# Start-up schedule of a fused spiral-convolution and MoE block: dense-weight splitting shared between the Scalar and Vector engines, and the order of the early layer-norm moments and scales

A Trainium2 kernel in raw Bass, reviewed for correctness before it was run.

## The reference

~~~python
import numpy as np
import jax
import jax.numpy as jnp
def _softmax(x, axis=-1):
    return jax.nn.softmax(x, axis=axis)
def _gelu(x):
    return jax.nn.gelu(x, approximate=True)
def _silu(x):
    return jax.nn.silu(x)
def _sigmoid(x):
    return jax.nn.sigmoid(x)
def _layernorm(x, axis=-1, eps=1e-05):
    m = jnp.mean(x, axis=axis, keepdims=True)
    v = jnp.var(x, axis=axis, keepdims=True)
    return (x - m) / jnp.sqrt(v + eps)
def _scatter_add(tgt, idx, src, axis=0):
    return tgt.at[idx].add(src)
def _segment_sum(src, seg, n):
    return jax.ops.segment_sum(src, seg, n)
kernel_name = 'mk_seq_preln_d1_jaxref_r8_c9708e'
def setup_inputs(seed: int=0):
    np.random.seed(seed)
    _w = jnp.asarray
    def _L0_attn_setup():
        import jax, jax.numpy as jnp
        import numpy as np
        B, L, D, FF = (4, 512, 128, 512)
        EPS = 1e-05
        def _layernorm(x, gamma, beta):
            mu = jnp.mean(x, axis=-1, keepdims=True)
            var = jnp.var(x, axis=-1, keepdims=True)
            return (x - mu) * jax.lax.rsqrt(var + EPS) * gamma + beta
        def _spiral_conv(x, phazor_re, phazor_im, phazor_init_re, phazor_init_im, last_conv_re, last_conv_im):
            length = x.shape[1]
            phazor_raw = phazor_re + 1j * phazor_im
            mag = jnp.abs(phazor_raw)
            phazor = phazor_raw / mag * jnp.exp(-mag)
            t = jnp.arange(length)[:, None]
            prog = jnp.power(phazor[None, :], t)
            phazor_init = phazor_init_re + 1j * phazor_init_im
            filt = prog * phazor_init[None, :]
            filt_fft = jnp.fft.fft(filt, n=2 * length, axis=0)
            x_fft = jnp.fft.fft(x.astype(jnp.complex64), n=2 * length, axis=1)
            conv = jnp.fft.ifft(filt_fft[None] * x_fft, axis=1)[:, :length]
            last_conv = last_conv_re + 1j * last_conv_im
            last_conv = jax.lax.stop_gradient(last_conv)
            conv_with_past = conv + last_conv[None, None, :] * prog[None] * phazor[None, None, :]
            return conv_with_past.real
        key = jax.random.key(seed)
        ks = jax.random.split(key, 10)
        return {'x': jax.random.normal(ks[0], (B, L, D), dtype=jnp.float32), 'ln_gamma': jnp.ones((D,), dtype=jnp.float32), 'ln_beta': jnp.zeros((D,), dtype=jnp.float32), 'phazor_re': jax.random.normal(ks[1], (D,), dtype=jnp.float32), 'phazor_im': jax.random.normal(ks[2], (D,), dtype=jnp.float32), 'phazor_init_re': jax.random.normal(ks[3], (D,), dtype=jnp.float32), 'phazor_init_im': jax.random.normal(ks[4], (D,), dtype=jnp.float32), 'last_conv_re': jax.random.normal(ks[5], (D,), dtype=jnp.float32), 'last_conv_im': jax.random.normal(ks[6], (D,), dtype=jnp.float32), 'w1': jax.random.normal(ks[7], (D, FF), dtype=jnp.float32) * 0.02, 'b1': jnp.zeros((FF,), dtype=jnp.float32), 'w2': jax.random.normal(ks[8], (FF, D), dtype=jnp.float32) * 0.02, 'b2': jnp.zeros((D,), dtype=jnp.float32)}
    _L0_attn_in = _L0_attn_setup()
    def _L0_ffn_setup():
        import jax, jax.numpy as jnp
        import numpy as np
        S, B, H, F, E, K = (256, 2, 128, 256, 8, 2)
        def _moe_forward(hidden_states, router_w, w1, b1, w2, b2):
            s, b, h = hidden_states.shape
            T = s * b
            x = hidden_states.reshape(T, h)
            logits = jnp.einsum('th,eh->te', x, router_w)
            topk_logits, topk_idx = jax.lax.top_k(logits, K)
            probs = jax.nn.softmax(topk_logits, axis=-1)
            combine = jnp.zeros((T, E), dtype=x.dtype)
            combine = combine.at[jnp.arange(T)[:, None], topk_idx].add(probs.astype(x.dtype))
            hmid = jnp.einsum('th,efh->etf', x, w1) + b1[:, None, :]
            hmid = jax.nn.gelu(hmid, approximate=False)
            y = jnp.einsum('etf,ehf->eth', hmid, w2) + b2[:, None, :]
            out = jnp.einsum('eth,te->th', y, combine)
            return out.reshape(s, b, h)
        key = jax.random.key(seed)
        ks = jax.random.split(key, 6)
        std = 0.02
        return {'hidden_states': jax.random.normal(ks[0], (S, B, H), dtype=jnp.float32), 'router_w': jax.random.normal(ks[1], (E, H), dtype=jnp.float32) * std, 'w1': jax.random.normal(ks[2], (E, F, H), dtype=jnp.float32) * (1.0 / np.sqrt(H)), 'b1': jnp.zeros((E, F), dtype=jnp.float32), 'w2': jax.random.normal(ks[3], (E, H, F), dtype=jnp.float32) * (1.0 / np.sqrt(F)), 'b2': jnp.zeros((E, H), dtype=jnp.float32)}
    _L0_ffn_in = _L0_ffn_setup()
    _d = {'L0_attn_x': _L0_attn_in['x'], 'L0_attn_ln_gamma': _L0_attn_in['ln_gamma'], 'L0_attn_ln_beta': _L0_attn_in['ln_beta'], 'L0_attn_phazor_re': _L0_attn_in['phazor_re'], 'L0_attn_phazor_im': _L0_attn_in['phazor_im'], 'L0_attn_phazor_init_re': _L0_attn_in['phazor_init_re'], 'L0_attn_phazor_init_im': _L0_attn_in['phazor_init_im'], 'L0_attn_last_conv_re': _L0_attn_in['last_conv_re'], 'L0_attn_last_conv_im': _L0_attn_in['last_conv_im'], 'L0_attn_w1': _L0_attn_in['w1'], 'L0_attn_b1': _L0_attn_in['b1'], 'L0_attn_w2': _L0_attn_in['w2'], 'L0_attn_b2': _L0_attn_in['b2'], 'L0_ffn_router_w': _L0_ffn_in['router_w'], 'L0_ffn_w1': _L0_ffn_in['w1'], 'L0_ffn_b1': _L0_ffn_in['b1'], 'L0_ffn_w2': _L0_ffn_in['w2'], 'L0_ffn_b2': _L0_ffn_in['b2']}
    _x0 = _d['L0_attn_x']
    _d['L0_attn_x'] = jax.random.normal(jax.random.fold_in(jax.random.key(seed), 1), (8, 1024, 128), dtype=_x0.dtype)
    del _x0
    return _d
def reference(L0_attn_x, L0_attn_ln_gamma, L0_attn_ln_beta, L0_attn_phazor_re, L0_attn_phazor_im, L0_attn_phazor_init_re, L0_attn_phazor_init_im, L0_attn_last_conv_re, L0_attn_last_conv_im, L0_attn_w1, L0_attn_b1, L0_attn_w2, L0_attn_b2, L0_ffn_router_w, L0_ffn_w1, L0_ffn_b1, L0_ffn_w2, L0_ffn_b2):
    def _L0_attn_ref(x, ln_gamma, ln_beta, phazor_re, phazor_im, phazor_init_re, phazor_init_im, last_conv_re, last_conv_im, w1, b1, w2, b2):
        import jax, jax.numpy as jnp
        import numpy as np
        B, L, D, FF = (4, 512, 128, 512)
        EPS = 1e-05
        def _layernorm(x, gamma, beta):
            mu = jnp.mean(x, axis=-1, keepdims=True)
            var = jnp.var(x, axis=-1, keepdims=True)
            return (x - mu) * jax.lax.rsqrt(var + EPS) * gamma + beta
        def _spiral_conv(x, phazor_re, phazor_im, phazor_init_re, phazor_init_im, last_conv_re, last_conv_im):
            length = x.shape[1]
            phazor_raw = phazor_re + 1j * phazor_im
            mag = jnp.abs(phazor_raw)
            phazor = phazor_raw / mag * jnp.exp(-mag)
            t = jnp.arange(length)[:, None]
            prog = jnp.power(phazor[None, :], t)
            phazor_init = phazor_init_re + 1j * phazor_init_im
            filt = prog * phazor_init[None, :]
            filt_fft = jnp.fft.fft(filt, n=2 * length, axis=0)
            x_fft = jnp.fft.fft(x.astype(jnp.complex64), n=2 * length, axis=1)
            conv = jnp.fft.ifft(filt_fft[None] * x_fft, axis=1)[:, :length]
            last_conv = last_conv_re + 1j * last_conv_im
            last_conv = jax.lax.stop_gradient(last_conv)
            conv_with_past = conv + last_conv[None, None, :] * prog[None] * phazor[None, None, :]
            return conv_with_past.real
        h = _layernorm(x, ln_gamma, ln_beta)
        h = _spiral_conv(h, phazor_re, phazor_im, phazor_init_re, phazor_init_im, last_conv_re, last_conv_im)
        x1 = h + x
        h = _layernorm(x1, ln_gamma, ln_beta)
        h = jax.nn.silu(h @ w1 + b1) @ w2 + b2
        return h + x1
    def _L0_ffn_ref(hidden_states, router_w, w1, b1, w2, b2):
        import jax, jax.numpy as jnp
        import numpy as np
        S, B, H, F, E, K = (256, 2, 128, 256, 8, 2)
        def _moe_forward(hidden_states, router_w, w1, b1, w2, b2):
            s, b, h = hidden_states.shape
            T = s * b
            x = hidden_states.reshape(T, h)
            logits = jnp.einsum('th,eh->te', x, router_w)
            topk_logits, topk_idx = jax.lax.top_k(logits, K)
            probs = jax.nn.softmax(topk_logits, axis=-1)
            combine = jnp.zeros((T, E), dtype=x.dtype)
            combine = combine.at[jnp.arange(T)[:, None], topk_idx].add(probs.astype(x.dtype))
            hmid = jnp.einsum('th,efh->etf', x, w1) + b1[:, None, :]
            hmid = jax.nn.gelu(hmid, approximate=False)
            y = jnp.einsum('etf,ehf->eth', hmid, w2) + b2[:, None, :]
            out = jnp.einsum('eth,te->th', y, combine)
            return out.reshape(s, b, h)
        return _moe_forward(hidden_states, router_w, w1, b1, w2, b2)
    x = L0_attn_x
    x = x + _L0_attn_ref(_layernorm(x, axis=-1), L0_attn_ln_gamma, L0_attn_ln_beta, L0_attn_phazor_re, L0_attn_phazor_im, L0_attn_phazor_init_re, L0_attn_phazor_init_im, L0_attn_last_conv_re, L0_attn_last_conv_im, L0_attn_w1, L0_attn_b1, L0_attn_w2, L0_attn_b2)
    x = x + _L0_ffn_ref(_layernorm(x, axis=-1), L0_ffn_router_w, L0_ffn_w1, L0_ffn_b1, L0_ffn_w2, L0_ffn_b2)
    return x
_drawn_inputs = setup_inputs
def setup_inputs(seed=0):
    import zlib
    import numpy as np
    out = dict(_drawn_inputs(seed))
    spreads = {'L0_attn_ln_gamma': (1.0, 0.2),
     'L0_attn_ln_beta': (0.0, 0.1),
     'L0_attn_b1': (0.0, 0.334),
     'L0_attn_b2': (0.0, 0.1),
     'L0_ffn_b1': (0.0, 0.386),
     'L0_ffn_b2': (0.0, 0.269)}
    factors = {'L0_attn_last_conv_re': 5.383, 'L0_attn_last_conv_im': 8.0}
    for name, (base, spread) in spreads.items():
        noise = np.random.default_rng([zlib.crc32(name.encode()), seed]).standard_normal(out[name].shape)
        drawn = base * np.exp(spread * noise) if base else spread * noise
        out[name] = jnp.asarray(drawn.astype(out[name].dtype))
    for name, factor in factors.items():
        out[name] = (out[name] * factor).astype(out[name].dtype)
    return out
~~~

## The kernel before

This version passed the check below.

Parts that the change does not touch are left out, as marked.

~~~python
import concourse.bass as bass
from concourse import mybir
from contextlib import ExitStack
BATCHES, LENGTH, D = 8, 1024, 128
FF = 512
EXPERTS, EF = 8, 256
TILE = 128
TPB = LENGTH // TILE
TILES = BATCHES * TPB
HALF = 512
FC = FF // 128
EC = EF // 128
EPS = 1e-5
(GAMMA, BETA, P_RE, P_IM, INIT_RE, INIT_IM, LAST_RE, LAST_IM) = range(8)
B1 = 8
MB1 = B1 + FC
MB2 = MB1 + EXPERTS * EC
COLS = MB2 + EXPERTS
EXP_HALVINGS = 7
EXP_DEGREE = 10
EXP_LARGEST = 104.0
LARGE = 3.0e38
STEP = 32
POWERS = 10
SPARE = 8
def block_moe_kernel(nc, x, cols, w1, w2, b2, router, mw1, mw2, out):
    f32 = mybir.dt.float32
    f32r = mybir.dt.float32r
    ALU = mybir.AluOpType
    ACT = mybir.ActivationFunctionType
    AX = mybir.AxisListType.X
# ... lines 32 to 34 left out
    with ctx:
        def sb(name, shape, dt=f32):
            return ctx.enter_context(nc.sbuf_tensor(name, shape, dt))
        def sem(name):
            return ctx.enter_context(nc.semaphore(name))
        resid = sb("resid", [128, TILES, D])
        par = sb("par", [128, COLS])
        w1_hi = sb("w1_hi", [128, FF], f32r)
        w1_lo = sb("w1_lo", [128, FF], f32r)
        w2_sb = sb("w2_sb", [128, FC, D])
        b1_all = sb("b1_all", [128, FC])
        b2_hi_lo = sb("b2_hi_lo", [2, HALF], f32r)
        ones = sb("ones", [2, 128], f32r)
        mw1_hi = sb("mw1_hi", [128, EXPERTS * EF], f32r)
# ... lines 49 to 53 left out
        router_lo = sb("router_lo", [128, 128], f32r)
        ident = sb("ident", [128, 128])
        rank = sb("rank", [128, 1, EXPERTS])
        hid_hi = [[sb(f"hid_hi{c}{q}", [128, LENGTH], f32r) for q in range(2)] for c in range(EC)]
        hid_lo = [[sb(f"hid_lo{c}{q}", [128, LENGTH], f32r) for q in range(2)] for c in range(EC)]
        h_hi, h_lo = hid_hi[0][0], hid_lo[0][0]
        xm_hi = [sb(f"xm_hi{q}", [128, LENGTH], f32r) for q in range(2)]
        xm_lo = [sb(f"xm_lo{q}", [128, LENGTH], f32r) for q in range(2)]
        work = sb("work", [128, 20, LENGTH])
        def slot(k):
            return work[:, k, :]
        def tiled(ap):
            return ap.rearrange("p (j d) -> p j d", d=D)
        in_re, in_im, out_re, out_im = slot(0), slot(1), slot(2), slot(3)
        hn, xn = tiled(slot(4)), tiled(slot(5))
        u, vr, vi = slot(6), slot(7), slot(8)
        x1, h2 = tiled(slot(9)), tiled(slot(10))
        silu = [slot(11), slot(12)]
        mw1_sb = work[:, 13:15, :].rearrange("p a b -> p (a b)")
        mw2_sb = work[:, 15:17, :].rearrange("p a b -> p (a b)")
        b2_rows, b2_lo = work[0:2, 18, 0:HALF], work[0:2, 18, HALF:LENGTH]
        b2_hi = xm_hi[0][0:2, 0:HALF]
        w1_sb, w1_g = work[:, 17, 0:FF], work[:, 17, FF:2 * FF]
        weight = [slot(e) for e in range(EXPERTS)]
        xm = tiled(slot(8))
        total = [slot(9), slot(10)]
        part = [slot(11), slot(12)]
        hid = [[slot(13), slot(14)], [slot(15), slot(16)]]
        result = tiled(slot(17))
        logit_t = work[0:EXPERTS, 18, :]
        comb_t = work[0:EXPERTS, 19, :]
        cst = sb("cst", [128, 32])
        ecs = sb("ecs", [128, 8])
        yk = sb("yk", [128, EXP_DEGREE])
        zz = sb("zz", [128, POWERS, 2])
        sq = sb("sq", [128, 4])
        low_high = sb("low_high", [128, 2, 2, STEP])
        prod = sb("prod", [128, 4, 2, STEP])
        stats0 = sb("stats0", [128, TPB, 6])
        stats1 = sb("stats1", [128, TPB, 6])
        stats2 = sb("stats2", [128, TPB, 6])
        mom0 = sb("mom0", [128, TPB, 2])
        mom1 = sb("mom1", [128, TPB, 2])
        mom2 = sb("mom2", [128, TPB, 2])
# ... lines 98 to 112 left out
        logits = sb("logits", [128, TPB, EXPERTS])
        first = sb("first", [128, TPB, EXPERTS])
        second = sb("second", [128, TPB, EXPERTS])
        scored = sb("scored", [128, TPB, EXPERTS])
        comb = sb("comb", [128, TPB, EXPERTS])
# ... lines 118 to 123 left out
        comb_dram = nc.dram_tensor("comb_weights", (BATCHES, EXPERTS, LENGTH), f32, kind="Internal").ap()
        def pair(name):
            return ctx.enter_context(nc.psum_tensor(name, [128, LENGTH], f32))
        turn_p = pair("turn_p")
        up_p = [pair("up_p0"), pair("up_p1")]
        down_p = pair("down_p")
        s_par = sem("params_loaded")
        s_w = sem("weights_loaded")
        s_mw = sem("expert_weights_loaded")
        s_x = sem("x_loaded")
        s_cd = sem("comb_weights_stored")
        s_cb = [sem(f"comb_weights_spread{e}") for e in range(EXPERTS)]
        s_store = sem("block_stored")
        s_pc = sem("pool_const_order")
        s_vc = sem("vector_const_order")
        s_ident = sem("identity_ready")
        s_mag = sem("magnitude_ready")
        s_decay = sem("decay_ready")
        s_low_high = sem("table_factors_ready")
        s_ore = sem("out_re_ready")
        s_oim = sem("out_im_products_ready")
        s_ire = sem("init_products_ready")
        s_tab = sem("tables_ready")
        s_wsplit = sem("weights_split")
        s_mwhi = sem("expert_weights_high")
        s_b1raw = sem("bias_product_done")
        s_b1 = sem("bias_ready")
        s_po = sem("pool_order")
        s_vo = sem("vector_order")
        s_x0m = sem("x0_moments")
        s_sc0 = sem("x0_scales")
        s_un = sem("x0_unscale")
        s_hn = sem("hn_ready")
        s_xn = sem("xn_ready")
        s_t1 = sem("hn_turned")
        s_u = sem("u_ready")
        s_ui = sem("u_im_ready")
        s_vi = sem("v_im_ready")
        s_ti = sem("out_im_ready")
        s_conv = sem("conv_ready")
        s_t2 = sem("conv_turned")
        s_x1 = sem("x1_ready")
        s_x1m = sem("x1_moments")
        s_sc1 = sem("x1_scales")
        s_h2 = sem("h2_ready")
        s_base = sem("residual_ready")
# ... lines 170 to 205 left out
        LAST = BATCHES - 1
        def after(eng, semaphore, count):
            if not isinstance(count, int) or count > 0:
                eng.wait_ge(semaphore, count)
        def batch_of(t, b):
            return t[:, bass.ds(b * TPB, TPB), :]
        def tile_of(t, b, j):
            return t[:, bass.ds(b * TPB + j, 1), :].rearrange("p a d -> p (a d)")
        def half(ap, h):
            return ap[:, h * HALF:(h + 1) * HALF]
        fast = [low_high[:, m, 0:1, :].to_broadcast([128, STEP, STEP]) for m in range(2)]
        slow = [low_high[:, m, 1, :].unsqueeze(2).to_broadcast([128, STEP, STEP]) for m in range(2)]
        def grid(ap):
            return ap.rearrange("p (h l) -> p h l", l=STEP)
        def some(h):
            return slice(h * TPB // 2, (h + 1) * TPB // 2)
        def live(b):
            return not isinstance(b, int) or 0 <= b <= LAST
        @block.sync
        def _(sp):
            sp.dma_start(par[:, :], cols).then_inc(s_par, 16)
            sp.dma_start(batch_of(resid, 0), x_dram[0, :, :, :]).then_inc(s_x, 16)
            for dst, src in ((w1_sb, w1), (w2_sb[:, :, :], w2.rearrange("(c p) d -> p c d", p=128)),
                             (b2_rows, b2), (router_sb[:, :], router)):
                sp.dma_start(dst, src).then_inc(s_w, 16)
            sp.dma_start(mw1_sb, mw1).then_inc(s_mw, 16)
            sp.dma_start(tiled(mw2_sb), mw2.rearrange("e (c p) d -> p (e c) d", p=128)).then_inc(s_mw, 16)
            with sp.Fori(1, BATCHES) as b:
                sp.wait_ge(s_x, b * 16)
                sp.dma_start(batch_of(resid, b), x_dram[bass.ds(b, 1), :, :, :].rearrange("a p j d -> (a p) j d"))\
                    .then_inc(s_x, 16)
            def store(n):
                sp.wait_ge(s_out, n + 1)
# ... lines 239 to 261 left out
        def _(pool):
# ... lines 263 to 276 left out
            g.memset(neg_one[:, :], -1.0)
            link(g.memset(ident[:, :], 0.0))
            g.affine_select(out=ident[:, :], in_=ident[:, :], compare_op=ALU.not_equal, fill=1.0, base=0,
                            pattern=[[-1, 128]], channel_multiplier=1).then_inc(s_ident, 1)
            pool.wait_ge(s_par, 16)
            link(g.tensor_tensor(ecs[:, 0:2], par[:, P_RE:P_RE + 2], par[:, P_RE:P_RE + 2], ALU.mult))
            link(g.tensor_tensor(ecs[:, 2:3], ecs[:, 0:1], ecs[:, 1:2], ALU.add))
            g.tensor_tensor(ecs[:, 3:4], ecs[:, 2:3], half_pow[:, 0:1], ALU.pow).then_inc(s_mag, 1)
            def decay():
                pool.wait_ge(s_mag, 1)
                y, q = ecs[:, 4:5], ecs[:, 5:6]
                link(g.tensor_scalar(y, ecs[:, 3:4], EXP_LARGEST, None, ALU.min))
                for k in range(EXP_DEGREE):
                    last = g.tensor_scalar(yk[:, k:k + 1], y, -1.0 / 2 ** EXP_HALVINGS, 1.0 / (k + 1), ALU.mult, ALU.mult)
                link(last)
                link(g.tensor_scalar(q, yk[:, EXP_DEGREE - 1:EXP_DEGREE], 1.0, None, ALU.add))
                for k in reversed(range(1, EXP_DEGREE - 1)):
                    link(g.tensor_scalar(q, q, yk[:, k:k + 1], 1.0, ALU.mult, ALU.add))
                link(g.tensor_tensor(q, q, yk[:, 0:1], ALU.mult))
                for _ in range(EXP_HALVINGS):
                    link(g.tensor_scalar(q, q, 2.0, q, ALU.add, ALU.mult))
                g.tensor_scalar(ecs[:, 6:7], q, 1.0, None, ALU.add).then_inc(s_decay, 1)
            def emit(i, base):
                ticks = 0
                b1, b2, b3 = i + 1, i + 2, i + 3
                def then(ins):
                    nonlocal ticks
                    ins.then_inc(s_po, 1)
                    ticks += 1
                    pool.wait_ge(s_po, base + ticks)
                if live(b3):
                    pool.wait_ge(s_x0m, b3 + 1)
                    after(pool, s_hn, b3)
                    var = mom0[:, :, 1]
                    g.tensor_tensor(var_eps[:, 0, :], var, eps[:, :], ALU.add)
                    g.tensor_tensor(tmp[:, 2, :], mom0[:, :, 0], neg_one[:, :], ALU.mult)
                    then(g.tensor_scalar(var_eps[:, 1, :], var, 1.0 + EPS, EPS * EPS, ALU.mult, ALU.add))
                    then(g.tensor_tensor(norm_pow[:, :, :].rearrange("p a b -> p (a b)"),
                                         var_eps[:, :, :].rearrange("p a b -> p (a b)"), neg_half[:, :], ALU.pow))
                    g.tensor_tensor(shift0[:, :], tmp[:, 2, :], norm_pow[:, 1, :], ALU.mult).then_inc(s_sc0, 1)
                if live(b1):
                    pool.wait_ge(s_x1m, b1 + 1)
                    after(pool, s_h2, b1)
                    g.tensor_tensor(tmp[:, 0, :], mom1[:, :, 0], neg_one[:, :], ALU.mult)
                    then(g.tensor_tensor(tmp[:, 1, :], mom1[:, :, 1], eps[:, :], ALU.add))
                    then(g.tensor_tensor(scale1[:, :], tmp[:, 1, :], neg_half[:, 0:TPB], ALU.pow))
                    g.tensor_tensor(shift1[:, :], tmp[:, 0, :], scale1[:, :], ALU.mult).then_inc(s_sc1, 1)
                if live(b2):
                    if isinstance(b2, int) and b2 == 0:
                        pool.wait_ge(s_tab, 1)
                    pool.wait_ge(s_u, b2 + 1)
                    after(pool, s_conv, b2)
                    g.tensor_tensor(vi, u, in_im, ALU.mult).then_inc(s_ui, 1)
                    pool.wait_ge(s_vi, b2 + 1)
                    g.tensor_tensor(vi, vi, out_im, ALU.mult).then_inc(s_ti, 1)
                if live(b1):
                    r = batch_of(resid, b1)
                    pool.wait_ge(s_x1, b1 + 1)
                    take_wait()
                    g.tensor_tensor(r, r, x1, ALU.add).then_inc(s_base, 1)
                if live(b3):
                    pool.wait_ge(s_sc0, b3 + 1)
                    after(pool, s_xn, b3)
                    then(g.tensor_tensor(tmp[:, 3, :], var_eps[:, 1, :], norm_pow[:, 1, :], ALU.mult))
                    g.tensor_tensor(unscale0[:, :, 0], tmp[:, 3, :], norm_pow[:, 0, :], ALU.mult).then_inc(s_un, 1)
                return ticks
            base = emit(-3, 0)
            decay()
            pool.wait_ge(s_low_high, 1)
            g.tensor_tensor(grid(out_im), slow[0], fast[1], ALU.mult)
            g.tensor_tensor(grid(in_im), slow[1], fast[0], ALU.mult).then_inc(s_oim, 1)
            for i in range(-2, 1):
                base += emit(i, base)
            whole = 2 + 2 + 1
            with pool.Fori(1, LAST - 3) as i:
                n = emit(i, (i - 1) * whole + base)
                assert n == whole
            base += whole * (LAST - 4)
            for i in range(LAST - 3, LAST):
                base += emit(i, base)
            def x2_scales(b, at):
                pool.wait_ge(s_x2m, b + 1)
# ... lines 359 to 364 left out
            def experts(n, q, more):
                for e in range(1, EXPERTS - 1 if isinstance(n, int) and n == LAST else EXPERTS):
                    pool.wait_ge(s_mul, n * (2 * EXPERTS) + (2 * e + 2))
                    after(pool, s_add, n * (EXPERTS - 1) + (e - 1))
                    g.tensor_tensor(total[q], total[q], part[e % 2], ALU.add).then_inc(s_add, 1)
                    if e == 3 and more:
                        x2_scales(n + 2, n * 2 + (base + 4))
            x2_scales(0, base)
            x2_scales(1, base + 2)
            experts(0, 0, True)
            with pool.Fori(0, (LAST - 3) // 2) as m:
# ... lines 376 to 381 left out
        def _(a):
            s = nc.scalar
            a.wait_ge(s_par, 16)
            def emit(i, pieces=()):
                b1, b2, b3 = i + 1, i + 2, i + 3
                pieces = list(pieces)
                def piece():
                    if pieces:
                        pieces.pop(0)()
                def mlp_act(c):
                    a.wait_ge(s_up, i * FC + (c + 1))
                    after(a, s_dn, i * FC + (c - 1))
                    s.activation(silu[c % 2], up_p[c % 2][:, :], ACT.Silu, bias=b1_all[:, c:c + 1]).then_inc(s_silu, 1)
                if live(i):
                    mlp_act(0)
                    mlp_act(1)
                if live(b2):
                    a.wait_ge(s_t1, b2 + 1)
                    after(a, s_t2, b2)
                    s.activation(u, turn_p[:, :], ACT.Identity, bias=par[:, BETA:BETA + 1],
                                 scale=par[:, GAMMA:GAMMA + 1]).then_inc(s_u, 1)
                if live(b1):
                    a.wait_ge(s_sc1, b1 + 1)
                    after(a, s_t3, b1)
                    for j in range(TPB):
                        last = s.activation(h2[:, j, :], x1[:, j, :], ACT.Identity, bias=shift1[:, j:j + 1],
                                            scale=scale1[:, j:j + 1])
                    last.then_inc(s_h2, 1)
                piece()
                if live(i):
                    mlp_act(2)
                piece()
                if live(i):
                    mlp_act(3)
                if live(b1):
                    a.wait_ge(s_t3, b1 + 1)
                    s.activation(h_hi[:, :], turn_p[:, :], ACT.Copy).then_inc(s_hi, 1)
                if live(b3):
                    a.wait_ge(s_sc0, b3 + 1)
                    after(a, s_t1, b3)
                    after(a, s_xn, b3)
                    for j in range(TPB):
                        last = s.activation(hn[:, j, :], tile_of(resid, b3, j), ACT.Identity, bias=shift0[:, j:j + 1],
                                            scale=norm_pow[:, 1, j:j + 1])
                    last.then_inc(s_hn, 1)
                while pieces:
                    piece()
            def norm(b, part=None):
                if part in (None, 0):
                    a.wait_ge(s_sc2, b + 1)
                    after(a, s_t4, b)
                tiles = range(TPB) if part is None else range(part * TPB // 4, (part + 1) * TPB // 4)
                for j in tiles:
                    last = s.activation(xm[:, j, :], tile_of(resid, b, j), ACT.Identity, bias=shift2[:, j:j + 1],
                                        scale=scale2[:, j:j + 1])
                if part in (None, 3):
                    last.then_inc(s_xm, 1)
            def high(b, q):
                a.wait_ge(s_t4, b + 1)
                after(a, s_mup, b * (EC * EXPERTS) - EC * EXPERTS)
                s.activation(xm_hi[q][:, :], turn_p[:, :], ACT.Copy).then_inc(s_xhi, 1)
            def logits_copy(b):
                a.wait_ge(s_rt, b + 1)
                s.activation(logit_t, turn_p[0:EXPERTS, :], ACT.Copy).then_inc(s_lt, 1)
            def tanh(b):
                a.wait_ge(s_gap, b + 1)
                s.activation(th[:, :, :], gap[:, :, :], ACT.Tanh, scale=0.5).then_inc(s_tanh, 1)
            def comb_copy(b):
                a.wait_ge(s_cm, b + 1)
                after(a, s_cd, b * 16)
                s.activation(comb_t, turn_p[0:EXPERTS, :], ACT.Copy).then_inc(s_ct, 1)
            def expert_weights():
                a.wait_ge(s_mw, 16 * 2)
                s.activation(mw2_hi[:, :], mw2_sb, ACT.Copy)
                s.activation(mw1_hi[:, :], mw1_sb, ACT.Copy).then_inc(s_mwhi, 1)
            emit(-3)
            a.wait_ge(s_ore, 1)
            s.activation(in_re, out_re, ACT.Copy, scale=par[:, INIT_RE:INIT_RE + 1])
            s.activation(vi, out_re, ACT.Copy, scale=par[:, INIT_IM:INIT_IM + 1]).then_inc(s_ire, 1)
            for i in range(-2, 0):
                emit(i)
            a.wait_ge(s_b1, 1)
            emit(0)
            with a.Fori(1, LAST - 3) as i:
                emit(i)
            for i in range(LAST - 3, LAST - 2):
                emit(i)
            emit(LAST - 2)
            expert_weights()
            emit(LAST - 1)
            norm(0)
            emit(LAST, (lambda: high(0, 0), lambda: logits_copy(0), lambda: tanh(0)))
            def gelu(n, e, c):
                a.wait_ge(s_mup, n * (EC * EXPERTS) + (EC * e + c + 1))
                after(a, s_elo, n * (EC * EXPERTS) + (EC * (e - 2) + c + 1))
                k = MB1 + e * EC + c
                s.activation(hid[c][e % 2], up_p[c][:, :], ACT.Gelu, bias=par[:, k:k + 1]).then_inc(s_gelu, 1)
            def hid_high(n, e, c, done):
                a.wait_ge(s_gelu, n * (EC * EXPERTS) + (EC * e + c + 1))
                after(a, s_edn, n * (2 * EXPERTS) + 2 * (e - 1))
                s.activation(hid_hi[c][e % 2][:, :], hid[c][e % 2], ACT.Copy).then_inc(done, 1)
            def both(n, e, first=None, second=None):
                gelu(n, e, 0)
                hid_high(n, e, 0, s_hi0)
                if first is not None:
                    first()
                gelu(n, e, 1)
                if second is not None:
                    second()
                hid_high(n, e, 1, s_hi1)
            def experts(n, q, more, second):
                for e in range(EXPERTS):
                    if more:
# ... lines 495 to 498 left out
                    if e + 1 < EXPERTS:
                        both(n, e + 1, (lambda: tanh(n + 1)) if more and e == 6 else None)
                    elif more:
                        both(n + 1, 0, None, lambda: comb_copy(n + 1))
                    if e == 0 and isinstance(n, int) and n == 0:
                        norm(1)
                    if second and e >= 4:
                        norm(n + 2, e - 4)
            both(0, 0, None, lambda: comb_copy(0))
            experts(0, 0, True, True)
            with a.Fori(0, (LAST - 3) // 2) as m:
# ... lines 510 to 515 left out
        def _(pe):
            t = nc.tensor
            def turned(src, done):
                for j in range(TPB):
                    last = t.transpose(turn_p[:, j * TILE:(j + 1) * TILE], src(j), ident[:, :])
                last.then_inc(done, 1)
            def split_product(dst, terms, done=None):
                for k, (w_hi, w_lo, x_hi, x_lo) in enumerate(terms):
                    t.matmul(dst, w_hi, x_lo, start=k == 0, stop=False)
                    t.matmul(dst, w_hi, x_hi, start=False, stop=False)
                    last = t.matmul(dst, w_lo, x_hi, start=False, stop=k == len(terms) - 1)
                if done is not None:
                    last.then_inc(done, 1)
            def up(dst, hi, lo, w_hi, w_lo, done):
# ... lines 530 to 545 left out
            def emit(i, pieces=()):
# ... lines 547 to 559 left out
                if live(b2):
                    pe.wait_ge(s_hn, b2 + 1)
                    after(pe, s_x1, b2)
                    turned(lambda j: hn[:, j, :], s_t1)
# ... lines 564 to 571 left out
                if live(b1):
                    pe.wait_ge(s_h2, b1 + 1)
                    if live(b2):
                        pe.wait_ge(s_u, b2 + 1)
                    turned(lambda j: h2[:, j, :], s_t3)
                if live(i):
# ... lines 578 to 604 left out
            def total_turn(n, q):
                pe.wait_ge(s_add, n * (EXPERTS - 1) + (EXPERTS - 1))
                pe.wait_ge(s_ct, n + 2)
                turned(lambda j: total[q][:, j * TILE:(j + 1) * TILE], s_otr)
            pe.wait_ge(s_ident, 1)
            pe.wait_ge(s_w, 16 * 4)
            pe.wait_ge(s_par, 16)
            for c in range(FC):
# ... lines 613 to 634 left out
            def expert_down(n, e):
                if isinstance(n, int) and n == 0 and e == 0:
                    pe.wait_ge(s_x2, BATCHES)
                pe.wait_ge(s_elo, n * (EC * EXPERTS) + (EC * e + EC))
# ... lines 639 to 645 left out
            def experts(n, q, before, more):
                for e in range(EXPERTS):
# ... lines 648 to 652 left out
                    expert_down(n, e)
                    if e == 0 and before:
                        total_turn(n - 1, 1 - q)
                    if more:
# ... lines 657 to 672 left out
            for h in range(2):
                pe.wait_ge(s_last, h + 1)
                for j in range(TPB)[some(h)]:
                    last = t.transpose(turn_p[:, j * TILE:(j + 1) * TILE], total[1][:, j * TILE:(j + 1) * TILE],
                                       ident[:, :])
                last.then_inc(s_lotr, 1)
        @block.vector
        def _(v):
# ... lines 681 to 685 left out
                v.wait_ge(s_vc, made[0])
            def take_wait():
                taken[0] += 1
                k = taken[0] % SPARE
                d.memset(spare_v[:, k:k + 1], 0.0)
            def statistics(src, stats, tiles=range(TPB)):
                take_wait()
                for j in tiles:
                    last = d.bn_stats(stats[:, j, :], src(j))
                return last
            def aggregates(stats, mom, done):
                take_wait()
                for j in range(TPB):
                    last = d.bn_aggr(mom[:, j, :], stats[:, j, :])
                last.then_inc(done, 1)
            def moments(src, stats, mom, at, done):
                statistics(src, stats).then_inc(s_vo, 1)
                v.wait_ge(s_vo, at + 1)
                aggregates(stats, mom, done)
            def emit(i, base, piece=None):
                ticks = 0
                first = isinstance(i, int) and i == -2
                b0, b1, b2, b4 = i - 1, i + 1, i + 2, i + 4
                def then(ins):
                    nonlocal ticks
                    ins.then_inc(s_vo, 1)
                    ticks += 1
                    v.wait_ge(s_vo, base + ticks)
                if live(b0):
                    v.wait_ge(s_dn, i * FC)
                    v.wait_ge(s_base, i)
                    r = batch_of(resid, b0)
                    d.tensor_tensor(r, tiled(down_p[:, :]), r, ALU.add).then_inc(s_x2, 1)
                if live(b1):
                    v.wait_ge(s_t2, b1 + 1)
                    v.wait_ge(s_xn, b1 + 1)
                    after(v, s_base, b1)
                    after(v, s_h2, b1)
                    d.tensor_tensor(x1, xn, tiled(turn_p[:, :]), ALU.add).then_inc(s_x1, 1)
                    v.wait_ge(s_x1, b1 + 1)
                    after(v, s_sc1, b1)
                    moments(lambda j: x1[:, j, :], stats1, mom1, base + ticks, s_x1m)
                    ticks += 1
                def rotate():
                    decay = ecs[:, 6:7].to_broadcast([128, LENGTH])
                    v.wait_ge(s_u, b2 + 1)
                    then(d.tensor_tensor(vr, u, in_re, ALU.mult))
                    then(d.tensor_tensor_scan(vr, decay, vr, cst[:, 16:17], ALU.mult, ALU.add))
                    v.wait_ge(s_ui, b2 + 1)
                    d.tensor_tensor_scan(vi, decay, vi, cst[:, 17:18], ALU.mult, ALU.add).then_inc(s_vi, 1)
                    then(d.tensor_tensor(vr, vr, out_re, ALU.mult))
                def convolution():
                    v.wait_ge(s_ti, b2 + 1)
                    d.tensor_tensor(u, vr, vi, ALU.subtract).then_inc(s_conv, 1)
                if first:
                    rotate()
                if live(b2):
                    v.wait_ge(s_hn, b2 + 1)
                    v.wait_ge(s_un, b2 + 1)
                    d.tensor_tensor(xn, hn, unscale0[:, :, :].to_broadcast([128, TPB, D]), ALU.mult).then_inc(s_xn, 1)
                if first:
                    convolution()
                if live(b4):
                    v.wait_ge(s_x, b4 * 16 + 16)
                    after(v, s_sc0, b4)
                    moments(lambda j: tile_of(resid, b4, j), stats0, mom0, base + ticks, s_x0m)
                    ticks += 1
                if piece is not None:
                    piece()
                if live(b2) and not first:
                    rotate()
                if live(b1):
                    v.wait_ge(s_hi, b1 + 1)
                    d.tensor_tensor(h_lo[:, :], turn_p[:, :], h_hi[:, :].bitcast(f32), ALU.subtract).then_inc(s_lo, 1)
                if live(b2) and not first:
                    convolution()
                return ticks
            def weights():
                v.wait_ge(s_w, 16 * 4)
                v.wait_ge(s_ident, 1)
                link(d.tensor_copy(b2_hi, b2_rows))
                link(d.tensor_tensor(b2_lo, b2_rows, b2_hi.bitcast(f32), ALU.subtract))
                link(d.tensor_scalar(b2_rows, b2_hi.bitcast(f32), ident[0:2, 0:1], None, ALU.mult))
                d.scalar_tensor_tensor(out=b2_hi_lo[:, :], in0=b2_lo, scalar=ident[0:2, 1:2], in1=b2_rows,
                                       op0=ALU.mult, op1=ALU.add)
                link(d.tensor_scalar(w1_g, w1_sb, par[:, GAMMA:GAMMA + 1], None, ALU.mult))
                link(d.tensor_copy(w1_hi[:, :], w1_g))
                d.tensor_tensor(w1_lo[:, :], w1_g, w1_hi[:, :].bitcast(f32), ALU.subtract).then_inc(s_wsplit, 1)
                v.wait_ge(s_b1raw, 1)
                d.tensor_tensor(b1_all[:, :], down_p[:, 0:FC], par[:, B1:B1 + FC], ALU.add).then_inc(s_b1, 1)
            def expert_weights():
                v.wait_ge(s_mw, 16 * 2)
                d.memset(router_hi[:, :].bitcast(f32), 0.0)
                link(d.memset(router_lo[:, :].bitcast(f32), 0.0))
                link(d.tensor_copy(router_hi[:, 0:EXPERTS], router_sb[:, :]))
                v.wait_ge(s_mwhi, 1)
                d.tensor_tensor(router_lo[:, 0:EXPERTS], router_sb[:, :], router_hi[:, 0:EXPERTS].bitcast(f32),
                                ALU.subtract)
                d.tensor_tensor(mw2_lo[:, :], mw2_sb, mw2_hi[:, :].bitcast(f32), ALU.subtract)
                d.tensor_tensor(mw1_lo[:, :], mw1_sb, mw1_hi[:, :].bitcast(f32), ALU.subtract).then_inc(s_wsplit, 1)
                for e in range(EXPERTS):
                    last = d.memset(rank[:, :, e:e + 1], float(EXPERTS - e))
                link(last)
            def tables(between):
                v.wait_ge(s_mag, 1)
                link(d.reciprocal(cst[:, 0:1], ecs[:, 3:4]))
                link(d.tensor_scalar(zz[:, 0, :], par[:, P_RE:P_RE + 2], cst[:, 0:1], None, ALU.mult))
                for k in range(1, POWERS):
                    d.tensor_tensor(sq[:, 0:2], zz[:, k - 1, :], zz[:, k - 1, :], ALU.mult)
# ... lines 795 to 797 left out
                    if k % 2 == 0 or k == POWERS - 1:
# ... lines 799 to 801 left out
                        link(d.tensor_scalar(zz[:, k, :], zz[:, k, :], sq[:, 3:4], None, ALU.mult))
                link(d.tensor_scalar(cst[:, 16:18], par[:, LAST_RE:LAST_RE + 2], zz[:, 0, 0:1], None, ALU.mult))
                link(d.tensor_scalar(cst[:, 18:20], par[:, LAST_RE:LAST_RE + 2], zz[:, 0, 1:2], None, ALU.mult))
                d.tensor_tensor(cst[:, 16:17], cst[:, 16:17], cst[:, 19:20], ALU.subtract)
                d.tensor_tensor(cst[:, 17:18], cst[:, 17:18], cst[:, 18:19], ALU.add)
                re, im = low_high[:, 0, :, :], low_high[:, 1, :, :]
                d.memset(re[:, :, 0:1], 1.0)
                link(d.memset(im[:, :, 0:1], 0.0))
                d.tensor_scalar(cst[:, 20:21], par[:, INIT_RE:INIT_RE + 1], -1.0, None, ALU.mult)
                n, k = 1, 0
                while n < STEP:
# ... lines 813 to 833 left out
                d.scalar_tensor_tensor(out=in_im, in0=out_im, scalar=cst[:, 20:21], in1=vi, op0=ALU.mult, op1=ALU.add)
                d.scalar_tensor_tensor(out=in_re, in0=out_im, scalar=par[:, INIT_IM:INIT_IM + 1], in1=in_re,
                                       op0=ALU.mult, op1=ALU.add).then_inc(s_tab, 1)
            SOME = 5
            def x2_stats(b, part=None, at=None):
                src = lambda j: tile_of(resid, b, j)
                if part != 1:
                    v.wait_ge(s_x2, b + 1)
                    after(v, s_sc2, b)
                    last = statistics(src, stats2, range(TPB if part is None else SOME))
                if part == 1:
                    last = statistics(src, stats2, range(SOME, TPB))
                if part != 0:
                    last.then_inc(s_vo, 1)
                    v.wait_ge(s_vo, b + ((base if at is None else at) + 1))
                    aggregates(stats2, mom2, s_x2m)
            emit(-4, 0)
# ... lines 851 to 877 left out
            ORDER = 5 + 1 + 5 + 3
            class Choice:
                def __init__(self, b):
                    self.b, self.ticks = b, 0
                def then(self, ins):
                    ins.then_inc(s_tv, 1)
                    self.ticks += 1
                    v.wait_ge(s_tv, self.b * ORDER + self.ticks)
                def choose(self, top, onehot):
                    then = self.then
# ... lines 888 to 903 left out
                def probabilities(self):
# ... lines 905 to 909 left out
                    self.then(d.tensor_tensor(second[:, :, :], second[:, :, :], wide(prob[:, 1, :, :]), ALU.mult))
                    d.tensor_tensor(comb[:, :, :], first[:, :, :], second[:, :, :], ALU.add).then_inc(s_comb, 1)
                    assert self.ticks == ORDER, self.ticks
            emit(LAST, base)
# ... lines 914 to 935 left out
            def finish(n):
                v.wait_ge(s_otr, n + 1)
                d.tensor_tensor(result, tiled(turn_p[:, :]), batch_of(resid, n), ALU.add).then_inc(s_out, 1)
            def experts(n, q, before, more, second):
                if more:
                    c = Choice(n + 1)
# ... lines 942 to 979 left out
            for h in range(2):
                v.wait_ge(s_lotr, h + 1)
                d.tensor_tensor(result[:, some(h), :], tiled(turn_p[:, :])[:, some(h), :],
                                batch_of(resid, LAST)[:, some(h), :], ALU.add).then_inc(s_out, 1)
def kernel(**inputs):
    import numpy as np
# ... lines 986 to 994 left out
    arrays = {
# ... lines 996 to 999 left out
        "b2": np.tile(p[a + "b2"], (2, HALF // D)),
# ... lines 1001 to 1006 left out
    args = [nc.dram_tensor(k, v.shape, mybir.dt.from_np(v.dtype), kind="ExternalInput").ap()
            for k, v in arrays.items()]
    args.append(nc.dram_tensor("out", (BATCHES, LENGTH, D), mybir.dt.float32, kind="ExternalOutput").ap())
# ... lines 1010 to 1012 left out
~~~

## The change

The change shortens the pipeline fill before the steady loop. The high parts of `w1` and `b2`, the gamma-scaled `w1_g` and the row-masked bias move to ScalarE, which would otherwise wait for the first scales; VectorE keeps only the subtractions and the final bias combination. The statistics of batch 2 leave VectorE's trip -2 and run in trip -1 after `xn`, and those of batch 3 run at the end of that trip. GpSimd correspondingly computes the batch-2 scales after it has released `s_ui`, so the first rotations and `x1` are not held up behind statistics that are not needed yet.

~~~diff
--- before.py
+++ after.py
@@ -72,8 +72,9 @@
         mw1_sb = work[:, 13:15, :].rearrange("p a b -> p (a b)")
         mw2_sb = work[:, 15:17, :].rearrange("p a b -> p (a b)")
         b2_rows, b2_lo = work[0:2, 18, 0:HALF], work[0:2, 18, HALF:LENGTH]
         b2_hi = xm_hi[0][0:2, 0:HALF]
+        b2_first = work[0:2, 19, 0:HALF]
         w1_sb, w1_g = work[:, 17, 0:FF], work[:, 17, FF:2 * FF]
         weight = [slot(e) for e in range(EXPERTS)]
         xm = tiled(slot(8))
         total = [slot(9), slot(10)]
@@ -144,8 +145,10 @@
         s_oim = sem("out_im_products_ready")
         s_ire = sem("init_products_ready")
         s_tab = sem("tables_ready")
         s_wsplit = sem("weights_split")
+        s_aw = sem("scalar_weight_order")
+        s_whi = sem("weights_high")
         s_mwhi = sem("expert_weights_high")
         s_b1raw = sem("bias_product_done")
         s_b1 = sem("bias_ready")
         s_po = sem("pool_order")
@@ -303,9 +306,9 @@
                     nonlocal ticks
                     ins.then_inc(s_po, 1)
                     ticks += 1
                     pool.wait_ge(s_po, base + ticks)
-                if live(b3):
+                def scales():
                     pool.wait_ge(s_x0m, b3 + 1)
                     after(pool, s_hn, b3)
                     var = mom0[:, :, 1]
                     g.tensor_tensor(var_eps[:, 0, :], var, eps[:, :], ALU.add)
@@ -313,8 +316,11 @@
                     then(g.tensor_scalar(var_eps[:, 1, :], var, 1.0 + EPS, EPS * EPS, ALU.mult, ALU.add))
                     then(g.tensor_tensor(norm_pow[:, :, :].rearrange("p a b -> p (a b)"),
                                          var_eps[:, :, :].rearrange("p a b -> p (a b)"), neg_half[:, :], ALU.pow))
                     g.tensor_tensor(shift0[:, :], tmp[:, 2, :], norm_pow[:, 1, :], ALU.mult).then_inc(s_sc0, 1)
+                late = isinstance(i, int) and i == -1
+                if live(b3) and not late:
+                    scales()
                 if live(b1):
                     pool.wait_ge(s_x1m, b1 + 1)
                     after(pool, s_h2, b1)
                     g.tensor_tensor(tmp[:, 0, :], mom1[:, :, 0], neg_one[:, :], ALU.mult)
@@ -326,8 +332,10 @@
                         pool.wait_ge(s_tab, 1)
                     pool.wait_ge(s_u, b2 + 1)
                     after(pool, s_conv, b2)
                     g.tensor_tensor(vi, u, in_im, ALU.mult).then_inc(s_ui, 1)
+                    if late:
+                        scales()
                     pool.wait_ge(s_vi, b2 + 1)
                     g.tensor_tensor(vi, vi, out_im, ALU.mult).then_inc(s_ti, 1)
                 if live(b1):
                     r = batch_of(resid, b1)
@@ -453,8 +461,16 @@
             def expert_weights():
                 a.wait_ge(s_mw, 16 * 2)
                 s.activation(mw2_hi[:, :], mw2_sb, ACT.Copy)
                 s.activation(mw1_hi[:, :], mw1_sb, ACT.Copy).then_inc(s_mwhi, 1)
+            a.wait_ge(s_w, 16 * 4)
+            a.wait_ge(s_ident, 1)
+            s.activation(b2_hi, b2_rows, ACT.Copy).then_inc(s_aw, 1)
+            s.activation(w1_g, w1_sb, ACT.Copy, scale=par[:, GAMMA:GAMMA + 1]).then_inc(s_aw, 1)
+            a.wait_ge(s_aw, 1)
+            s.activation(b2_first, b2_hi.bitcast(f32), ACT.Copy, scale=ident[0:2, 0:1])
+            a.wait_ge(s_aw, 2)
+            s.activation(w1_hi[:, :], w1_g, ACT.Copy).then_inc(s_whi, 1)
             emit(-3)
             a.wait_ge(s_ore, 1)
             s.activation(in_re, out_re, ACT.Copy, scale=par[:, INIT_RE:INIT_RE + 1])
             s.activation(vi, out_re, ACT.Copy, scale=par[:, INIT_IM:INIT_IM + 1]).then_inc(s_ire, 1)
@@ -703,10 +719,10 @@
                 v.wait_ge(s_vo, at + 1)
                 aggregates(stats, mom, done)
             def emit(i, base, piece=None):
                 ticks = 0
-                first = isinstance(i, int) and i == -2
-                b0, b1, b2, b4 = i - 1, i + 1, i + 2, i + 4
+                first, second = (isinstance(i, int) and i == k for k in (-2, -1))
+                b0, b1, b2, b3, b4 = i - 1, i + 1, i + 2, i + 3, i + 4
                 def then(ins):
                     nonlocal ticks
                     ins.then_inc(s_vo, 1)
                     ticks += 1
@@ -725,8 +741,14 @@
                     v.wait_ge(s_x1, b1 + 1)
                     after(v, s_sc1, b1)
                     moments(lambda j: x1[:, j, :], stats1, mom1, base + ticks, s_x1m)
                     ticks += 1
+                def x_moments(b):
+                    nonlocal ticks
+                    v.wait_ge(s_x, b * 16 + 16)
+                    after(v, s_sc0, b)
+                    moments(lambda j: tile_of(resid, b, j), stats0, mom0, base + ticks, s_x0m)
+                    ticks += 1
                 def rotate():
                     decay = ecs[:, 6:7].to_broadcast([128, LENGTH])
                     v.wait_ge(s_u, b2 + 1)
                     then(d.tensor_tensor(vr, u, in_re, ALU.mult))
@@ -744,13 +766,10 @@
                     v.wait_ge(s_un, b2 + 1)
                     d.tensor_tensor(xn, hn, unscale0[:, :, :].to_broadcast([128, TPB, D]), ALU.mult).then_inc(s_xn, 1)
                 if first:
                     convolution()
-                if live(b4):
-                    v.wait_ge(s_x, b4 * 16 + 16)
-                    after(v, s_sc0, b4)
-                    moments(lambda j: tile_of(resid, b4, j), stats0, mom0, base + ticks, s_x0m)
-                    ticks += 1
+                if live(b4) and not first:
+                    x_moments(b3 if second else b4)
                 if piece is not None:
                     piece()
                 if live(b2) and not first:
                     rotate()
@@ -758,19 +777,16 @@
                     v.wait_ge(s_hi, b1 + 1)
                     d.tensor_tensor(h_lo[:, :], turn_p[:, :], h_hi[:, :].bitcast(f32), ALU.subtract).then_inc(s_lo, 1)
                 if live(b2) and not first:
                     convolution()
+                if second:
+                    x_moments(b4)
                 return ticks
             def weights():
-                v.wait_ge(s_w, 16 * 4)
-                v.wait_ge(s_ident, 1)
-                link(d.tensor_copy(b2_hi, b2_rows))
+                v.wait_ge(s_whi, 1)
                 link(d.tensor_tensor(b2_lo, b2_rows, b2_hi.bitcast(f32), ALU.subtract))
-                link(d.tensor_scalar(b2_rows, b2_hi.bitcast(f32), ident[0:2, 0:1], None, ALU.mult))
-                d.scalar_tensor_tensor(out=b2_hi_lo[:, :], in0=b2_lo, scalar=ident[0:2, 1:2], in1=b2_rows,
+                d.scalar_tensor_tensor(out=b2_hi_lo[:, :], in0=b2_lo, scalar=ident[0:2, 1:2], in1=b2_first,
                                        op0=ALU.mult, op1=ALU.add)
-                link(d.tensor_scalar(w1_g, w1_sb, par[:, GAMMA:GAMMA + 1], None, ALU.mult))
-                link(d.tensor_copy(w1_hi[:, :], w1_g))
                 d.tensor_tensor(w1_lo[:, :], w1_g, w1_hi[:, :].bitcast(f32), ALU.subtract).then_inc(s_wsplit, 1)
                 v.wait_ge(s_b1raw, 1)
                 d.tensor_tensor(b1_all[:, :], down_p[:, 0:FC], par[:, B1:B1 + FC], ALU.add).then_inc(s_b1, 1)
             def expert_weights():
~~~

## The check

The check is the build for the chip, then a run in the instruction-level simulator with its race detector on. The run must end, and the outputs must be finite and agree with the reference within bounds. The ways it can end:

A. it passes
B. a data race: two accesses to the same memory (SBUF, PSUM or DRAM) that nothing orders, a PSUM bank conflict among them
C. a semaphore race: a wait that different increments can meet, or an increment or clear that is not ordered with a wait and can change what the wait sees
D. deadlock or hang: instructions wait on each other for ever, whether the build finds the cycle, the simulator stops, or the run times out
E. NaN or inf turns up in an output or on the way
F. wrong values: finite, but they differ from the reference by more than the check allows
G. a read of memory that was never written or still holds another tile's data, or an access out of bounds
H. the build refuses the kernel: no space, an operand or instruction that the hardware rules do not allow, or a check of the builder such as low-precision accumulation
I. the chip stops the program with an error

## The review, before the run

**ScalarE weight chain.** This code is new, so its ordering comes first.
- Inputs: `b2_rows`, `w1_sb` and `ident` are covered by `a.wait_ge(s_w, 16 * 4)` and `a.wait_ge(s_ident, 1)`. `par` is covered by the earlier `a.wait_ge(s_par, 16)`.
- `s_aw` is incremented only by ScalarE, in order: 1 for `b2_hi`, 2 for `w1_g`. `b2_first` reads `b2_hi` after `a.wait_ge(s_aw, 1)`, and `w1_hi` reads `w1_g` after `a.wait_ge(s_aw, 2)`. Both same-engine read-after-writes therefore have a semaphore.
- `b2_first` has no increment of its own, but it precedes `w1_hi`, which raises `s_whi`. The existing `mw2_hi`/`mw1_hi` pair relies on the same in-order completion.

**VectorE `weights()`.** It no longer waits on `s_w` or `s_ident`. `s_whi` follows ScalarE's waits on both, so `b2_rows`, `ident` and later `router_sb` are ordered through it. The old kernel already relied on such chains: ScalarE reads `resid` behind `s_sc0` alone. `link` still guards `b2_lo`.

**Buffers.**
- `b2_first` is slot 19, partitions 0-1. Its next known user is `comb_t`, written after `s_cm`, far behind `s_wsplit`.
- `b2_hi` lies in `xm_hi[0]`, rewritten by `high(0, 0)` only after `s_t4`.
- `b2_rows` is no longer overwritten, so `b2_lo` reads the raw bias.
- `w1_g` and `w1_sb` sit in slot 17, reused by `result` much later.

**Values.** `ident[0:2, 0:1]` is [1, 0] and `ident[0:2, 1:2]` is [0, 1]. Row 0 becomes the high part and row 1 the low part, as before. Copy with a pointer scale and Copy into f32r both already occur in this kernel.

**Moments on VectorE.** Trips -4 and -3 give batches 0 and 1. Trip -2 gives none. Trip -1 gives `b3` = 2, then `b4` = 3; trip 0 gives 4. No batch is lost or repeated. `mom0` is protected by `after(v, s_sc0, b)`: batch 2 waits for 2 and batch 3 for 3, so GpSimd has finished reading the previous moments.

**Tick counts.** VectorE trip -2 falls from 4 to 3 and trip -1 rises from 5 to 6, so the sum stays 9. `x_moments` uses `base + ticks` at the call. GpSimd's trip -1 still has 2 + 2 + 1 = 5, numbered in the new order.

**Deadlock, trip -1.**
- VectorE: `x1(0)` needs `s_t2` 1; `xn(1)` needs `s_hn` 2 and `s_un` 2. `s_hn` 2 and `s_un` 2 come from trip -2 work; `s_t2` 1 comes from PE's trip -1, behind `s_conv` 1 of trip -2. Then `x_moments(2)` needs `s_sc0` 2 and gives `s_x0m` 3.
- GpSimd: `s_x1m` 1, `s_u` 2 and `s_conv` 1 give `s_ui` 2. `scales()` needs `s_x0m` 3 and `s_hn` 2 and gives `s_sc0` 3. Only then does it wait for `s_vi` 2.
- VectorE's `rotate()` needs `s_u` 2 and `s_ui` 2, both raised without it. `convolution()` needs `s_ti` 2, and `x_moments(3)` needs `s_sc0` 3, already raised before `s_ti`.
- ScalarE's `hn(2)` needs `s_sc0` 3, `s_t1` 2 and `s_xn` 2. Trip 0's `scales()` needs `s_x0m` 4 and `s_hn` 3. No cycle.
- ScalarE's new first waits depend only on unconditional DMAs and GpSimd's identity.

**Overwrites on GpSimd.** Late `scales()` rewrites `norm_pow` and `shift0` after `s_hn` 2. `unscale0` is still written after `s_xn` 2. `tmp` columns 0 and 1 are separate from 2.

**PSUM.** The new ScalarE code touches none. `h_lo` still precedes `s_conv` on VectorE, so the order of `turn_p` reads and writes is unchanged.

**Names.** The local `second` hides the buffer `second` only inside `emit`, which does not use that buffer.

**Least trust:** the hidden VectorE driver after `emit(-4, 0)`. A hard-coded base for trip -1 would now wait for one tick too many and hang. GpSimd's visible driver accumulates returned ticks, and the 9-tick sum protects later trips.

Chances: A 90%, B 3%, C 1%, D 3%, E 0.5%, F 1%, G 0.5%, H 1%, I 0%.

Forecast: A.

## The result

The version passed the check.

## Which parts matter

Each of these was run through the same check:

- the change without its part at lines 457 to 457 (from `emit(-3)`) of the kernel before: deadlocked ("DeadlockException: Deadlock detected! / simulate(): machine quiescent with 29 timeline(s) still parked — deadlock: /   core 0 I-2023: parked on DeviceAcquire { device: Engine { engine: PE, component: WAIT_STAGE }, role: OTHER, parts: DeviceParts { mask: 65535, mode: 0 } }")
- the change without its part at lines 748 to 772 (from `if live(b4):`) of the kernel before: passed the check

## Why

**The weight chain on ScalarE is the only source of `s_whi`.** The chain stands before `emit(-3)` and ends with `s.activation(w1_hi[:, :], w1_g, ACT.Copy).then_inc(s_whi, 1)`. VectorE's `weights()` opens with `v.wait_ge(s_whi, 1)`. The semaphore is new, so the change shows every use of it: one increment and one wait.

The run without the chain decides this place. ScalarE's code then goes straight to `emit(-3)`, and VectorE's `weights()` still holds the wait, so it waits for an increment that no line makes. That run deadlocked. The tool's line names a PE timeline parked on `WAIT_STAGE`, not `s_whi`; that the stall starts at `weights()` is read from the code. That it reaches PE is inferred.

**Inside the chain.** `b2_hi` and `w1_g` raise `s_aw` to 1 and 2. `b2_first` reads `b2_hi` after the wait for 1, and `w1_hi` reads `w1_g` after the wait for 2. Without those waits, two reads would follow writes of the same engine with no semaphore (not run). `b2_first` has no increment, but it is issued before `w1_hi`, whose completion raises `s_whi`.

**The dropped waits.** `weights()` no longer waits on `s_w` or `s_ident`. ScalarE waits on both before its first copy, so `s_whi` carries that order to VectorE's reads of `b2_rows` and `ident`.

**Moments.** VectorE trips -4 and -3 do batches 0 and 1, trip -2 does none, trip -1 does 2 and then 3, and trip 0 does 4. Each stands behind `after(v, s_sc0, b)`, which waits for nothing at batch 0. Had the closing `x_moments(b4)` of trip -1 been forgotten, VectorE in trip 0 would stand at the moments of batch 4 waiting for `s_sc0` 4. GpSimd would stand at the start of its trip 0 waiting for `s_x0m` 4. Each would wait for the other (not run).

**Where GpSimd's late scales sit.** `scales()` comes after `s_ui` is raised and before `pool.wait_ge(s_vi, b2 + 1)`. In the second run with a part left out, VectorE keeps its old order: in trip -1 the moments of batch 3, which need `s_sc0` 3, come before `rotate()`, which raises `s_vi` 2. That run passed, so this GpSimd placement serves both VectorE orders. Had `scales()` followed the `s_vi` wait, that mixed version would have closed a cycle, while the order in the change would not (not run).

The same run kept the old `weights()`, so ScalarE and VectorE both wrote `b2_hi`, `w1_g` and `w1_hi`, and no race was reported. Some order between them must come from the call site of `weights()`, which is not printed. A wait that follows `s_hn` 1 would give it, since the chain precedes `emit(-3)` on ScalarE.

**Ticks.** VectorE's trips -2 and -1 count 3 and 6 after the change, 4 and 5 before. The driver was not edited and both versions passed, which fits a base taken from the returned count. A base for trip -1 fixed with the old count of 4 for trip -2 would have hung trip -1 (not run).

**Not settled.** No run shows whether the `s_aw` waits are needed, whether the GpSimd part alone matters, or whether the new order is faster. The VectorE reordering is not needed to pass this check beside the ScalarE and GpSimd parts of the change, as the second run, which kept the old `weights()` too, shows.

## On a chip

The pass leaves open the values that ScalarE's Copy with a pointer scale and its rounding into f32r give on silicon; no chip run is shown. The split absorbs a small difference in the high part, because `w1_lo` is `w1_g` minus the `w1_hi` actually stored (this rests on the code). The order of `b2_first` before `s_whi` rests on in-order completion in ScalarE, which fits the strict FIFO queue that the Trainium skill's "PSUM — Partial Sum Buffer" states.

## The review in hindsight

The forecast was right. The deciding steps were the trip -1 walk over three engines with semaphore values, which showed that `scales()` itself waits for `s_x0m` 3 and `s_hn` 2, and the list of the batches of trips -4 to 0 with none lost or repeated.

Its least-trusted place was the VectorE driver that is not printed. It noted that 3 + 6 equals 4 + 5, and that a fixed base for trip -1 would hang. The passes before and after the change, with that driver unedited, speak against a fixed old base.

It followed `s_whi` as an order for `b2_rows`, `ident` and `router_sb`. It did not say that this is a new semaphore with exactly one increment, so that all of VectorE's `weights()` depends on that ScalarE block. The run without the block showed that dependence. It is an omission, not a wrong step.

## What to carry to other kernels

When work moves from one engine to another, check the new hand-over semaphore first: count its increments and waits, and see that the producer waits for everything the consumer stopped waiting for. The run without the producer block deadlocked. When statistics are moved between pipeline trips, list the batch each trip handles and the tick count it returns, and walk the trip on every engine with semaphore values. Where a version passes both with and without a reordering, as with the VectorE order here, left out together with the new `weights()`, that reordering was not needed to pass that check beside the parts left in place; the pass does not settle other combinations, so walk their waits again.
